# Attention phase: tensor-engine transposes for part of the normalised input, decay affine moved to GpSimd with delayed state stores, and retimed FFN start and tail

A Trainium2 kernel in raw Bass for eight cores, reviewed for correctness before it was run.

## The reference

~~~python
import numpy as np
import jax
import jax.numpy as jnp
def _softmax(x, axis=-1):
    return jax.nn.softmax(x, axis=axis)
def _gelu(x):
    return jax.nn.gelu(x, approximate=True)
def _silu(x):
    return jax.nn.silu(x)
def _sigmoid(x):
    return jax.nn.sigmoid(x)
def _layernorm(x, axis=-1, eps=1e-5):
    m = jnp.mean(x, axis=axis, keepdims=True)
    v = jnp.var(x, axis=axis, keepdims=True)
    return (x - m) / jnp.sqrt(v + eps)
def _scatter_add(tgt, idx, src, axis=0):
    return tgt.at[idx].add(src)
def _segment_sum(src, seg, n):
    return jax.ops.segment_sum(src, seg, n)
kernel_name = 'mk_prb_d1_jaxref_1024_896dfb'
def setup_inputs(seed: int = 0):
    np.random.seed(seed)
    _w = jnp.asarray
    def _L0_attn_setup():
        import jax, jax.numpy as jnp
        import numpy as np
        D_MODEL = 1024
        B, S = (4, 4096)
        def _linear_scan(x_scan, a):
            def combine(l, r):
                al, xl = l
                ar, xr = r
                return (al * ar, ar * xl + xr)
            _, h = jax.lax.associative_scan(combine, (a, x_scan), axis=1)
            return h
        key = jax.random.key(seed)
        ks = jax.random.split(key, 4)
        scale = 1.0 / np.sqrt(D_MODEL)
        return {'x': jax.random.normal(ks[0], (B, S, D_MODEL), dtype=jnp.float32), 'Wg': jax.random.normal(ks[1], (D_MODEL, D_MODEL), dtype=jnp.float32) * scale, 'bg': jnp.zeros((D_MODEL,), dtype=jnp.float32), 'Wv': jax.random.normal(ks[2], (D_MODEL, D_MODEL), dtype=jnp.float32) * scale, 'bv': jnp.zeros((D_MODEL,), dtype=jnp.float32), 'Wd': jax.random.normal(ks[3], (D_MODEL, D_MODEL), dtype=jnp.float32) * scale, 'bd': jnp.ones((D_MODEL,), dtype=jnp.float32)}
    _L0_attn_in = _L0_attn_setup()
    def _L0_ffn_setup():
        import jax, jax.numpy as jnp
        import numpy as np
        HIDDEN = 1024
        INNER = 4096
        def _weight_quant(w):
            scale = 1.0 / jnp.clip(jnp.mean(jnp.abs(w)), 1e-05)
            wq = jnp.clip(jnp.round(w * scale), -1.0, 1.0) / scale
            return w + jax.lax.stop_gradient(wq - w)
        def _act_quant(x):
            scale = 127.0 / jnp.clip(jnp.max(jnp.abs(x), axis=-1, keepdims=True), 1e-05)
            xq = jnp.clip(jnp.round(x * scale), -128.0, 127.0) / scale
            return x + jax.lax.stop_gradient(xq - x)
        def _bitlinear(x, w):
            return jnp.einsum('bsi,oi->bso', _act_quant(x), _weight_quant(w))
        key = jax.random.key(seed)
        k0, k1, k2, k3 = jax.random.split(key, 4)
        x = jax.random.normal(k0, (4, 2048, HIDDEN), dtype=jnp.float32)
        w_gate = jax.random.normal(k1, (INNER, HIDDEN), dtype=jnp.float32) / np.sqrt(HIDDEN)
        w_up = jax.random.normal(k2, (INNER, HIDDEN), dtype=jnp.float32) / np.sqrt(HIDDEN)
        w_down = jax.random.normal(k3, (HIDDEN, INNER), dtype=jnp.float32) / np.sqrt(INNER)
        return {'x': x, 'w_gate': w_gate, 'w_up': w_up, 'w_down': w_down}
    _L0_ffn_in = _L0_ffn_setup()
    _d = {
        "L0_attn_x": _L0_attn_in["x"],
        "L0_attn_Wg": _L0_attn_in["Wg"],
        "L0_attn_bg": _L0_attn_in["bg"],
        "L0_attn_Wv": _L0_attn_in["Wv"],
        "L0_attn_bv": _L0_attn_in["bv"],
        "L0_attn_Wd": _L0_attn_in["Wd"],
        "L0_attn_bd": _L0_attn_in["bd"],
        "L0_ffn_w_gate": _L0_ffn_in["w_gate"],
        "L0_ffn_w_up": _L0_ffn_in["w_up"],
        "L0_ffn_w_down": _L0_ffn_in["w_down"],
    }
    _x0 = _d["L0_attn_x"]
    _d["L0_attn_x"] = jax.random.normal(jax.random.fold_in(jax.random.key(seed), 1), (8, 4096, 1024), dtype=_x0.dtype)
    del _x0
    return _d
def reference(L0_attn_x, L0_attn_Wg, L0_attn_bg, L0_attn_Wv, L0_attn_bv, L0_attn_Wd, L0_attn_bd, L0_ffn_w_gate, L0_ffn_w_up, L0_ffn_w_down):
    def _L0_attn_ref(x, Wg, bg, Wv, bv, Wd, bd):
        import jax, jax.numpy as jnp
        import numpy as np
        D_MODEL = 1024
        B, S = (4, 4096)
        def _linear_scan(x_scan, a):
            def combine(l, r):
                al, xl = l
                ar, xr = r
                return (al * ar, ar * xl + xr)
            _, h = jax.lax.associative_scan(combine, (a, x_scan), axis=1)
            return h
        g = jnp.einsum('bsd,de->bse', x, Wg) + bg
        v = jnp.einsum('bsd,de->bse', x, Wv) + bv
        d = jnp.einsum('bsd,de->bse', x, Wd) + bd
        x_scan = jax.nn.sigmoid(g) * jnp.tanh(v)
        a = 0.001 + 0.998 * jax.nn.sigmoid(d)
        return _linear_scan(x_scan, a)
    def _L0_ffn_ref(x, w_gate, w_up, w_down):
        import jax, jax.numpy as jnp
        import numpy as np
        HIDDEN = 1024
        INNER = 4096
        def _weight_quant(w):
            scale = 1.0 / jnp.clip(jnp.mean(jnp.abs(w)), 1e-05)
            wq = jnp.clip(jnp.round(w * scale), -1.0, 1.0) / scale
            return w + jax.lax.stop_gradient(wq - w)
        def _act_quant(x):
            scale = 127.0 / jnp.clip(jnp.max(jnp.abs(x), axis=-1, keepdims=True), 1e-05)
            xq = jnp.clip(jnp.round(x * scale), -128.0, 127.0) / scale
            return x + jax.lax.stop_gradient(xq - x)
        def _bitlinear(x, w):
            return jnp.einsum('bsi,oi->bso', _act_quant(x), _weight_quant(w))
        gate = jax.nn.silu(_bitlinear(x, w_gate))
        up = _bitlinear(x, w_up)
        return _bitlinear(gate * up, w_down)
    x = L0_attn_x
    xn = _layernorm(x, axis=-1)
    x = x + _L0_attn_ref(xn, L0_attn_Wg, L0_attn_bg, L0_attn_Wv, L0_attn_bv, L0_attn_Wd, L0_attn_bd) + _L0_ffn_ref(xn, L0_ffn_w_gate, L0_ffn_w_up, L0_ffn_w_down)
    return x
~~~

## The kernel before

This version passed the check below.

~~~python
import numpy as np
import concourse.bass as bass
import concourse.mybir as mybir
from concourse.bass_utils import run_bass_kernel_spmd
from contextlib import ExitStack
F32 = mybir.dt.float32
BF16 = mybir.dt.bfloat16
FP8 = mybir.dt.float8e4
I32 = mybir.dt.int32
I16 = mybir.dt.int16
AF = mybir.ActivationFunctionType
OP = mybir.AluOpType
AX = mybir.AxisListType
MAGIC = 12582912.0
RSQRT_SEED = 1597463007.0
T_TOK = 4096
D = 1024
INNER = 4096
TB = 512
NB = T_TOK // TB
NT = T_TOK // 128
EPS = 1e-5
SB0 = 16512
A0 = SB0
B0 = A0 + 32768
C0 = B0 + 32768
D0 = C0 + 32768
E0 = D0 + 65536
class Sem:
    def __init__(self, name):
        self.name = name
        self.h = None
        self.n = 0
class Line:
    def __init__(self, sem):
        self.sem = sem
        self.code = []
        self.passed = {}
    def need(self, toks):
        for tok in toks:
            if tok is None:
                continue
            sem, val = tok
            if self.passed.get(sem.name, 0) < val:
                self.passed[sem.name] = val
                self.code.append(lambda e, _s=sem, _v=val: e.wait_ge(_s.h, _v))
    def do(self, build, *toks):
        self.need(toks)
        sem = self.sem
        sem.n += 1
        self.code.append(lambda e, _b=build, _s=sem: _b(e).then_inc(_s.h, 1))
        return (sem, sem.n)
    def plain(self, build, *toks):
        self.need(toks)
        self.code.append(lambda e, _b=build: _b(e))
    def dma(self, sem, build, *toks):
        self.need(toks)
        sem.n += 16
        self.code.append(lambda e, _b=build, _s=sem: _b(e).then_inc(_s.h, 16))
        return (sem, sem.n)
    def run(self, e):
        for f in self.code:
            f(e)
def build_program():
    nc = bass.Bass("TRN2", target_bir_lowering=False)
    d_x = nc.dram_tensor("x", [T_TOK, D], F32, kind="ExternalInput").ap()
    d_xT = nc.dram_tensor("xT", [NB, 8, 128, TB], F32, kind="ExternalInput").ap()
    d_wa = nc.dram_tensor("wattn", [24, 2, 128, 512], F32, kind="ExternalInput").ap()
    d_w = [nc.dram_tensor(n, [16, 4, 128, 512], F32, kind="ExternalInput").ap() for n in ("wgate", "wup", "wdown")]
    d_bias = nc.dram_tensor("biasT", [128, 24], F32, kind="ExternalInput").ap()
    d_cst = nc.dram_tensor("consts", [128, 4], F32, kind="ExternalInput").ap()
    d_ones = nc.dram_tensor("ones", [128, 128], F32, kind="ExternalInput").ap()
    d_out = nc.dram_tensor("out", [NB, 8, 128, TB], F32, kind="ExternalOutput").ap()
    d_dp = nc.dram_tensor("scr_dp", [NB, 4, 128], F32, kind="Internal").ap()
    d_hT = nc.dram_tensor("scr_hT", [NB, 8, 128, TB], F32, kind="Internal").ap()
    es = ExitStack()
    def at(name, shape, dt, off):
        return nc.alloc_sbuf_tensor_at(name, shape, dt, offset=off)
    with es:
        Wq = [at("Wgq", [128, 16384 * 2], FP8, A0), at("Wuq", [128, 16384 * 2], FP8, B0),
              at("Wdq", [128, 16384 * 2], FP8, C0)]
        wa_stage = [at(f"wast{j}", [128, 1024], F32, C0 + j * 4096) for j in range(8)]
        Wa = at("Wa", [128, 24 * 1024], BF16, D0)
        xnT = [at(f"xnT{j}", [128, 8, TB], BF16, D0 + 49152 + j * 8192) for j in range(2)]
        qT = [at(f"qT{j}", [128, 32, TB], BF16, D0 + j * 32768) for j in range(2)]
        o = E0
        xs_off = [o, o + 4096]
        o += 8192
        tr = [at(f"tr{j}", [128, 1024], BF16, o + j * 2048) for j in range(3)]
        o += 6144
        xqT_off = o
        xqT = [at(f"xqT{j}", [128, 8, 128], BF16, o + j * 2048) for j in range(2)]
        o += 4096
        hx = [at(f"hx{j}", [128, TB], F32, o + j * 2048) for j in range(4)]
        xt = hx[2:4]
        hx_off = o
        o += 8192
        bc_off = o
        bc = at("bc", [128, TB], F32, o)
        o += 2048
        H_off = o
        H = at("H", [128, INNER], F32, o)
        o += 16384
        xin = [at("xin0", [128, D], F32, xs_off[0]), at("xin1", [128, D], F32, xs_off[1]),
               at("xin2", [128, D], F32, H_off + 8192), at("xin3", [128, D], F32, H_off + 12288)]
        sg = [at("sg0", [128, TB], F32, H_off), at("sg1", [128, TB], F32, H_off + 2048)]
        th = [at("th0", [128, TB], F32, H_off + 4096), at("th1", [128, TB], F32, xqT_off + 2048)]
        sd = [at("sd0", [128, TB], F32, H_off + 6144), at("sd1", [128, TB], F32, bc_off)]
        slot_at = [C0 + j * 8192 for j in range(4)] + [B0 + j * 8192 for j in range(4)]
        slot_at += [D0 + 32768 + j * 8192 for j in range(4)]
        slot32 = [at(f"slot{j}", [128, 2048], F32, a) for j, a in enumerate(slot_at)]
        low16 = [t[:].bitcast(I16).rearrange("p (n two) -> p n two", two=2)[:, :, 0] for t in slot32]
        junk = [at("junk0", [128, 2048], FP8, xqT_off), at("junk1", [128, 2048], FP8, bc_off)]
        sm = {"o": o}
        def small(name, cols, dt=F32):
            t = at(name, [128, cols], dt, sm["o"])
            sm["o"] += -(-cols * 4 // 32) * 32
            return t
        ones = small("ones_sb", 128)
        dps = small("dps", NT)
        bias = small("bias", 24)
        cst = small("cst", 4)
        carry = small("carry", 8)
        mv = at("mv", [128, NT, 2], F32, sm["o"])
        sm["o"] += NT * 8
        rstd = small("rstd", NT)
        bn = at("bn", [128, 4, 12], F32, sm["o"])
        sm["o"] += 192
        ve = small("ve", 4)
        n1 = small("n1", 4)
        n2 = small("n2", 4)
        acc = small("acc", 48)
        wsc = small("wsc", 24)
        dx = small("dx", 4)
        q_s = small("q_s", 16)
        dpall = small("dpall", NT)
        assert sm["o"] <= 229344, sm["o"]
        pb = [nc.alloc_psum_tensor(f"pb{j}", [128, 512], F32) for j in range(8)]
        sems = {}
        def sem(name):
            s = Sem(name)
            s.h = es.enter_context(nc.semaphore(name))
            sems[name] = s
            return s
        G = sem("G")
        pe, dve, act = Line(sem("PE_s")), Line(sem("DVE_s")), Line(sem("ACT_s"))
        sp, pool = Line(None), Line(None)
        XL = [sem(f"XL{j}") for j in range(4)]
        WL = [sem(f"WL{j}") for j in range(8)]
        UL = [sem(f"UL{j}") for j in range(12)]
        TR = [sem(f"TR{j}") for j in range(3)]
        HS = [sem(f"HS{j}") for j in range(4)]
        HL = [sem(f"HL{j}") for j in range(2)]
        XT = [sem(f"XT{j}") for j in range(2)]
        OS = [sem(f"OS{j}") for j in range(2)]
        DP, BC = sem("DP"), sem("BC")
        C_MAGIC = cst[:, 0:1]
        C_NMAGIC1 = cst[:, 1:2]
        for dst, src in ((cst, d_cst), (bias, d_bias), (ones, d_ones)):
            act.dma(G, lambda e, o=dst, i=src: e.dma_start(out=o[:], in_=i))
        consts_in = (G, G.n)
        ring = {"n": 0, "free": [None, None, None]}
        pending = []
        def flush():
            while pending:
                pending.pop(0)()
        def turn(fill, out_ap, done, *out_free):
            j = ring["n"] % 3
            ring["n"] += 1
            full = fill(tr[j], ring["free"][j])
            def transpose():
                tok = sp.dma(TR[j], lambda e, o=out_ap, i=tr[j]: e.dma_start_transpose(o, i[:]),
                             full, *out_free)
                ring["free"][j] = tok
                done(tok)
            pending.append(transpose)
        x_free = [None] * 4
        x_full = {}
        xnT_full = {}
        xnT_free = {}
        def load_x(i, j):
            x_full[i] = sp.dma(XL[j], lambda e, o=xin[j], i_=d_x[i * 128:(i + 1) * 128, :]:
                               e.dma_start(out=o[:], in_=i_), x_free[j])
        bn_done = {}
        def stats(i, j):
            t = i % 4
            a = dve.do(lambda e, o=bn[:, t, 0:6], i_=xin[j][:, 0:512]: e.bn_stats(o, i_), x_full[i])
            b = dve.do(lambda e, o=bn[:, t, 6:12], i_=xin[j][:, 512:1024]: e.bn_stats(o, i_))
            bn_done[i] = dve.do(lambda e, o=mv[:, i, :], i_=bn[:, t, :]: e.bn_aggr(o, i_), a, b)
        rstd_done = {}
        def newton(b):
            var4 = mv[:, 4 * b:4 * b + 4, 1]
            y = rstd[:, 4 * b:4 * b + 4]
            yi = y.bitcast(I32)
            t = dve.do(lambda e: e.tensor_scalar(ve[:], var4, EPS, None, OP.add), bn_done[4 * b + 3])
            t = dve.do(lambda e: e.tensor_scalar(n1[:].bitcast(I32), ve[:].bitcast(I32), 1, None, OP.logical_shift_right), t)
            t = dve.do(lambda e: e.tensor_scalar(yi, n1[:].bitcast(I32), -1.0, RSQRT_SEED, OP.mult, OP.add), t)
            for _ in range(3):
                t = dve.do(lambda e: e.tensor_tensor(n1[:], y, y, OP.mult), t)
                t = dve.do(lambda e: e.scalar_tensor_tensor(n2[:], n1[:], -0.5, ve[:], OP.mult, OP.mult), t)
                t = dve.do(lambda e: e.scalar_tensor_tensor(y, n2[:], 1.5, y, OP.add, OP.mult), t)
            rstd_done[b] = t
        def norm(i, j):
            b, t = divmod(i, 4)
            def fill(tile, free):
                tok = dve.do(lambda e, o=tile, i_=xin[j], m=mv[:, i, 0:1], r=rstd[:, i:i + 1]:
                             e.tensor_scalar(o[:], i_[:], m, r, OP.subtract, OP.mult),
                             rstd_done[b], free)
                x_free[j] = tok
                return tok
            turn(fill, xnT[b % 2][:, :, t * 128:(t + 1) * 128], xnT_full.setdefault(b, []).append, xnT_free.get(b - 2))
        wa_full = {}
        wa_free = {}
        wa_cast = {}
        def load_wa(t):
            wa_full[t] = sp.dma(WL[t % 8], lambda e, o=wa_stage[t % 8], i_=d_wa[t]:
                                e.dma_start(out=o[:].rearrange("p (a c) -> p a c", a=2),
                                            in_=i_.rearrange("a p c -> p a c")), wa_free[t - 8] if t >= 8 else None)
        def cast_wa(t):
            m, mat = divmod(t, 3)
            dst, src = Wa[:, t * 1024:(t + 1) * 1024], wa_stage[t % 8]
            if mat == 0 or (mat == 2 and m % 2):
                tok = act.do(lambda e: e.activation(dst, src[:], AF.Copy, bias=0.0, scale=1.0), wa_full[t])
            else:
                tok = dve.do(lambda e: e.tensor_copy(dst, src[:]), wa_full[t])
            wa_free[t] = tok
            wa_cast[t] = tok
        plan = []
        def put(mat, second, u, slot, load=True, keep=False):
            plan.append((mat, second, u, slot, load, keep))
        for u in range(16):
            put(0, 0, u, (u + 4) % 8, keep=u >= 11)
        for u in range(4, 8):
            put(1, 0, u, (4, 5, 6, 4)[u - 4])
        for k in range(5):
            put(0, 1, 11 + k, (15 + k) % 8, load=False)
            put(1, 0, 8 + k, (5, 6, 7, 4, 5)[k])
        for k in range(3):
            put(0, 1, k, k)
            put(1, 0, 13 + k, (6, 7, 4)[k])
        put(0, 1, 3, 3)
        put(0, 1, 4, 0)
        put(1, 0, 2, 2, keep=True)
        put(0, 1, 5, 1)
        for u in (3, 0, 1):
            put(1, 0, u, u, keep=True)
        for k in range(5):
            put(0, 1, 6 + k, (5, 6, 7, 4, 5)[k])
        for u in (2, 3, 0, 1):
            put(1, 1, u, u, load=False)
        for u in range(4, 16):
            put(1, 1, u, (6, 7, 2, 3, 0, 1, 7, 2, 3, 0, 1, 2)[u - 4])
        for k, u in enumerate(range(6, 16)):
            put(2, 0, u, (0, 1, 2, 3, 8, 9, 10, 11, 0, 1)[k])
        for u in range(6):
            put(2, 0, u, (2, 3, 8, 9, 10, 11)[u], keep=True)
        for u in range(6):
            put(2, 1, u, (2, 3, 8, 9, 10, 11)[u], load=False)
        for u in range(6, 16):
            put(2, 1, u, u - 4 if u < 8 else 8 + u % 4)
        n_p1 = [max(v for v, p in enumerate(plan) if p[0] == mat and not p[1]) + 1 for mat in range(3)]
        v_full = {}
        v_done = {}
        slot_free = {}
        sc_done = {}
        wq_done = {0: {}, 1: {}, 2: {}}
        abs_done = {}
        junk_done = [None, None]
        nv = {"load": 0, "done": 0}
        def load_visit(v):
            mat, _, u, slot, _, _ = plan[v]
            v_full[slot] = sp.dma(UL[slot], lambda e: e.dma_start(
                out=slot32[slot][:].rearrange("p (a c) -> p a c", a=4), in_=d_w[mat][u].rearrange("a p c -> p a c")),
                                    *slot_free.get(slot, ()))
        def loads(last, most):
            n = 0
            while nv["load"] < min(last, len(plan)) and n < most:
                v = nv["load"]
                if plan[v][4]:
                    if any(plan[w][3] == plan[v][3] for w in range(min(nv["done"], v), v)):
                        return
                    load_visit(v)
                    n += 1
                nv["load"] += 1
        def visit(v):
            mat, second, u, slot, load, keep = plan[v]
            buf = slot32[slot]
            full = [v_full[slot]] + ([] if load else slot_free[slot])
            c = 8 * mat
            if not second:
                col = acc[:, mat * 16 + u:mat * 16 + u + 1]
                if keep:
                    out = junk[mat // 2][:]
                    tok = act.do(lambda e: e.activation(out, buf[:], AF.Abs, bias=0.0, scale=1.0, accum_out=col,
                                                        saturate=False),
                                 *full, last_scan["t"] if mat == 2 else None, junk_done[mat // 2])
                    junk_done[mat // 2] = tok
                else:
                    tok = act.do(lambda e: e.activation(buf[:], buf[:], AF.Abs, bias=0.0, scale=1.0, accum_out=col),
                                 *full)
                slot_free[slot] = [tok]
                abs_done[mat] = tok
                return
            dst = Wq[mat][:, u * 2048:(u + 1) * 2048]
            over = slot_free[u // 4 + (0 if mat == 2 else 4)] if mat else ()
            s = wsc[:, c:c + 1]
            if mat < 2 and u % (2 if mat == 0 else 4) == 0:
                tok = dve.do(lambda e: e.tensor_scalar(buf[:], buf[:], s, MAGIC, OP.mult, OP.add), *full, sc_done[mat])
            else:
                tok = act.do(lambda e: e.activation(buf[:], buf[:], AF.Identity, bias=C_MAGIC, scale=s),
                             *full, sc_done[mat])
            tok = dve.do(lambda e: e.tensor_scalar(dst, low16[slot], 1.0, -1.0, OP.min, OP.max, saturate=False),
                         tok, *over)
            slot_free[slot] = [tok]
            wq_done[mat][u] = tok
        def visits_to(n):
            while nv["done"] < n:
                mat, second = plan[nv["done"]][:2]
                if second and mat not in sc_done:
                    return
                loads(nv["done"] + 1, 9)
                visit(nv["done"])
                nv["done"] += 1
        misc_free = {"t": None}
        last_scan = {"t": None}
        def mean_sum(mat):
            return dve.do(lambda e, o=wsc[:, 8 * mat + 5:8 * mat + 6], i=acc[:, mat * 16:mat * 16 + 16]:
                          e.tensor_reduce(o, i, AX.X, OP.add), abs_done[mat])
        def mean_bcast(mat, tok):
            return pe.do(lambda e, r=wsc[:, 8 * mat + 5:8 * mat + 6]:
                         e.matmul(pb[7][:, 0:1], ones[:], r, start=True, stop=True), tok, misc_free["t"])
        def mean_scales(mat, tok):
            c = 8 * mat
            col = [wsc[:, c + k:c + k + 1] for k in range(6)]
            t = dve.do(lambda e: e.tensor_scalar(col[4], pb[7][:, 0:1], 1.0 / (D * INNER), EPS, OP.mult, OP.max), tok)
            misc_free["t"] = t
            t = dve.do(lambda e: e.reciprocal(col[0], col[4]), t)
            t = dve.do(lambda e: e.reciprocal(col[1], col[0]), t)
            t = dve.do(lambda e: e.tensor_scalar(col[2], col[1], 0.5, None, OP.mult), t)
            sc_done[mat] = dve.do(lambda e: e.tensor_scalar(col[3], col[1], -0.5, None, OP.mult), t)
        xq_full = {}
        xq_scale = {}
        xqT_free = {}
        def ffn_x1(i):
            x = xin[i % 2]
            t = dve.do(lambda e, m=mv[:, i, 0:1], r=rstd[:, i:i + 1]:
                       e.tensor_scalar(x[:], x[:], m, r, OP.subtract, OP.mult), x_full[i])
            t = dve.do(lambda e: e.tensor_reduce(q_s[:, 0:1], x[:], AX.X, OP.max, apply_absolute_value=True), t)
            xq_max[i] = dve.do(lambda e: e.tensor_scalar(q_s[:, 1:2], q_s[:, 0:1], EPS, 1.0 / 127.0, OP.max, OP.mult), t)
            ts = dve.do(lambda e: e.reciprocal(q_s[:, 2:3], q_s[:, 1:2]), xq_max[i])
            xq_round[i] = act.do(lambda e: e.activation(x[:], x[:], AF.Identity, bias=C_MAGIC, scale=q_s[:, 2:3]), ts)
        def ffn_dx(i):
            j = 2 * (i % 2)
            dve.do(lambda e, o=dx[:, j:j + 1], w=wsc[:, 1:2]: e.tensor_scalar(o, q_s[:, 1:2], w, None, OP.mult),
                   xq_max[i], sc_done[0], silu_done.get(i - 2))
            xq_scale[i] = dve.do(lambda e, o=dx[:, j + 1:j + 2], w=wsc[:, 9:10]:
                                 e.tensor_scalar(o, q_s[:, 1:2], w, None, OP.mult), sc_done[1])
        xq_max = {}
        xq_round = {}
        silu_done = {}
        def ffn_x2(i):
            j = i % 2
            def fill(tile, free):
                tok = dve.do(lambda e, o=tile: e.tensor_scalar(o[:], xin[j][:], -MAGIC, None, OP.add),
                             xq_round[i], free)
                x_free[j] = tok
                return tok
            free = junk_done[0] if i == 0 else last_scan["t"] if i == 1 else xqT_free[i - 2]
            turn(fill, xqT[j][:], lambda tok: xq_full.update({i: tok}), free)
        load_x_order = [(0, j) for j in range(4)]
        for i, j in load_x_order:
            load_x(j, j)
        n_wa = {"n": 0}
        def load_wa_to(n):
            while n_wa["n"] < min(n, 24):
                load_wa(n_wa["n"])
                n_wa["n"] += 1
        load_wa_to(8)
        act.need([consts_in])
        pe.need([consts_in])
        t0 = dve.do(lambda e: e.memset(carry[:], 0.0))
        carry_tok = [t0] * 8
        for j in range(4):
            stats(j, j)
        newton(0)
        for j in range(4):
            norm(j, j)
            flush()
        for t in range(6):
            cast_wa(t)
        bank_free = [None] * 8
        h_free = [None] * 4
        h_stored = {}
        scan_done = {}
        step_rel = {}
        mean_tok = {}
        for b in range(NB):
            for m in range(8):
                s = 8 * b + m
                bk = [(3 * s + mat) % 7 for mat in range(3)]
                if b == 0:
                    load_wa_to(8 + 3 * (m + 2))
                if s == 6:
                    for j in range(4):
                        slot_free[j] = [wa_free[16 + 2 * j], wa_free[17 + 2 * j]]
                if s >= 5:
                    loads(68, 2)
                flush()
                if b == 0 and m == 1:
                    for j in range(4):
                        load_x(4 + j, j)
                toks = []
                for mat in range(3):
                    t = 3 * m + mat
                    bank = pb[bk[mat]]
                    pe.need([bank_free[bk[mat]]])
                    if m == 0 and mat == 0:
                        pe.need(xnT_full[b])
                    if b == 0:
                        pe.need([wa_cast[t]])
                    for k in range(8):
                        def mm(e, l=Wa[:, t * 1024 + k * 128:t * 1024 + (k + 1) * 128],
                               r=xnT[b % 2][:, k, :], o=bank[:], k=k):
                            return e.matmul(o, l, r, start=(k == 0), stop=(k == 7))
                        if k < 7:
                            pe.plain(mm)
                        else:
                            toks.append(pe.do(mm))
                if m == 7:
                    xnT_free[b] = toks[2]
                p = s % 2
                fr = scan_done.get(s - 2)
                a1 = act.do(lambda e, o=sg[p], i=pb[bk[0]], c=bias[:, m:m + 1]:
                            e.activation(o[:], i[:], AF.Sigmoid, bias=c, scale=1.0), toks[0], fr)
                a2 = act.do(lambda e, o=th[p], i=pb[bk[1]], c=bias[:, 8 + m:9 + m]:
                            e.activation(o[:], i[:], AF.Tanh, bias=c, scale=1.0), toks[1])
                a3 = act.do(lambda e, o=sd[p], i=pb[bk[2]], c=bias[:, 16 + m:17 + m]:
                            e.activation(o[:], i[:], AF.Sigmoid, bias=c, scale=1.0), toks[2])
                bank_free[bk[0]], bank_free[bk[1]], bank_free[bk[2]] = a1, a2, a3
                a4 = act.do(lambda e, o=sd[p]: e.activation(o[:], o[:], AF.Copy, bias=0.001, scale=0.998), a3)
                hj = s % 4
                d1 = dve.do(lambda e, o=sg[p], i=th[p]: e.tensor_tensor(o[:], o[:], i[:], OP.mult), a2)
                d2 = dve.do(lambda e, o=hx[hj], a=sd[p], i=sg[p], c=carry[:, m:m + 1]:
                            e.tensor_tensor_scan(o[:], a[:], i[:], c, OP.mult, OP.add),
                            a4, d1, h_free[hj], carry_tok[m])
                scan_done[s] = d2
                carry_tok[m] = dve.do(lambda e, o=carry[:, m:m + 1], i=hx[hj][:, TB - 1:TB]:
                                      e.tensor_copy(o, i), d2)
                h_free[hj] = h_stored[(b, m)] = pool.dma(
                    HS[hj], lambda e, o=d_hT[b, m], i=hx[hj]: e.dma_start(out=o, in_=i[:]), carry_tok[m])
                if b == 0 and m < 6:
                    for t in range(3 * (m + 2), 3 * (m + 3)):
                        cast_wa(t)
                norms = [(2 * m - 6, 2 * m - 5) if m in (3, 4) else (), (m,) if m < 4 else ()][b > 0]
                new = [(2 * m - 12, 2 * m - 11) if m in (6, 7) else (), (m - 4,) if m > 3 else ()][b > 0]
                if b == 0 and m in (2, 3):
                    for j in (2 * m - 4, 2 * m - 3):
                        stats(4 + j, j)
                if b == 0 and m == 3:
                    newton(1)
                for j in norms:
                    if b + 1 < NB:
                        norm(4 * (b + 1) + j, j)
                    if b + 2 < NB or (b + 2 == NB and j < 2):
                        pending.append(lambda i=(4 * (b + 2) if b + 2 < NB else 0) + j, j=j: load_x(i, j))
                if b + 2 < NB:
                    for j in new:
                        stats(4 * (b + 2) + j, j)
                    if m == 7:
                        newton(b + 2)
                for mat in (0, 1):
                    if mat not in mean_tok and nv["done"] >= n_p1[mat]:
                        mean_tok[mat] = [s, mean_sum(mat)]
                    if mat in mean_tok and mat not in sc_done and s == mean_tok[mat][0] + 3:
                        mean_scales(mat, mean_bcast(mat, mean_tok[mat][1]))
                visits_to(max(0, s - 6) if s < 23 else (17, 18, 20)[s - 23] if s < 26 else
                          20 + (s - 25) * 28 // 21 if s < 47 else min(64, 2 + s))
                if s == 57:
                    ffn_x1(0)
                if s == 58:
                    ffn_x2(0)
                if s == 61:
                    ffn_dx(0)
        visits_to(64)
        flush()
        last_scan["t"] = carry_tok[7]
        attn_done = (pe.sem, pe.sem.n)
        q_done = {}
        stt_done = {}
        qT_full = {}
        down_done = {}
        bc_tok = {"full": None, "free": None}
        dp_done = {}
        def group(i, s, mat, bank):
            pe.need([bank_free[bank]])
            if s == 0:
                pe.need([xq_full[i]])
            if i == 0:
                pe.need([wq_done[mat][2 * s], wq_done[mat][2 * s + 1]])
            for k in range(8):
                def mm(e, l=xqT[i % 2][:, k, :], r=Wq[mat][:, (s * 8 + k) * 512:(s * 8 + k + 1) * 512],
                       o=pb[bank][:], k=k):
                    return e.matmul(o, l, r, start=(k == 0), stop=(k == 7))
                if k < 7:
                    pe.plain(mm)
            return pe.do(mm)
        def silu(i, s, bank, tok):
            free = q_done[(i - 1, s // 2, 1)] if i > 0 else last_scan["t"]
            c = dx[:, 2 * (i % 2):2 * (i % 2) + 1]
            bank_free[bank] = silu_done[(i, s)] = act.do(
                lambda e, o=H[:, s * 512:(s + 1) * 512], p=pb[bank]:
                e.activation(o, p[:], AF.Silu, bias=0.0, scale=c), tok, free, xq_scale[i])
            silu_done[i] = silu_done[(i, s)]
        def hidden(i, s, bank, tok):
            c = dx[:, 2 * (i % 2) + 1:2 * (i % 2) + 2]
            bank_free[bank] = stt_done[(i, s)] = dve.do(
                lambda e, o=H[:, s * 512:(s + 1) * 512], p=pb[bank]:
                e.scalar_tensor_tensor(o, p[:], c, o, OP.mult, OP.mult), silu_done[(i, s)], tok, xq_scale[i])
            if s == 4:
                dve.do(lambda e: e.tensor_reduce(q_s[:, 4:5], H[:, 0:2048], AX.X, OP.max,
                                                 apply_absolute_value=True), stt_done[(i, 3)])
            if s == 6:
                dve.do(lambda e: e.tensor_reduce(q_s[:, 5:6], H[:, 2048:3072], AX.X, OP.max,
                                                 apply_absolute_value=True), stt_done[(i, 5)])
        def quant_scales(i):
            dp = dpall[:, i:i + 1]
            t = dve.do(lambda e: e.tensor_reduce(q_s[:, 6:7], H[:, 3072:4096], AX.X, OP.max,
                                                 apply_absolute_value=True), stt_done[(i, 7)])
            t = dve.do(lambda e: e.tensor_reduce(q_s[:, 7:8], q_s[:, 4:7], AX.X, OP.max), t)
            dp_done[i] = dve.do(lambda e: e.tensor_scalar(dp, q_s[:, 7:8], EPS, 1.0 / 127.0, OP.max, OP.mult), t)
            return dve.do(lambda e: e.reciprocal(q_s[:, 8:9], dp), dp_done[i])
        def quant_round(i, pc, tok):
            hp = H[:, pc * 1024:(pc + 1) * 1024]
            q_done[(i, pc, 0)] = act.do(lambda e: e.activation(hp, hp, AF.Identity, bias=C_MAGIC, scale=q_s[:, 8:9]),
                                        tok)
        def quant_turn(i, pc):
            b, t = divmod(i, 4)
            hp = H[:, pc * 1024:(pc + 1) * 1024]
            def fill(tile, free):
                q_done[(i, pc, 1)] = dve.do(lambda e, o=tile: e.tensor_scalar(o[:], hp, -MAGIC, None, OP.add),
                                            q_done[(i, pc, 0)], free)
                return q_done[(i, pc, 1)]
            free = [down_done[(b - 2, 7)]] if b >= 2 else [attn_done] if b == 0 else slot_free[8 + pc]
            turn(fill, qT[b % 2][:, pc * 8:(pc + 1) * 8, t * 128:(t + 1) * 128], qT_full.setdefault(b, []).append, *free)
            flush()
        def quant(i, s):
            for pc in ((0, 1), (2,), (3,))[s]:
                quant_round(i, pc, qtok["t"] if pc == 0 else None)
            for pc in ((0, 1), (2,), (3,))[s]:
                quant_turn(i, pc)
        qtok = {"t": None}
        def down_scale(b):
            cols = slice(4 * b, 4 * b + 4)
            t = dve.do(lambda e, w=wsc[:, 17:18]: e.tensor_scalar(dps[:, cols], dpall[:, cols], w, None, OP.mult),
                       dp_done[4 * b + 3], sc_done[2])
            dp_stored[b] = pool.dma(DP, lambda e: e.dma_start(out=d_dp[b].rearrange("t p -> p t"), in_=dps[:, cols],
                                                              allow_slow_non_contiguous=True), t)
        def down_scale_in(b):
            row = d_dp[b].rearrange("(o t) p -> o (t p)", o=1).to_broadcast([128, TB])
            bc_tok["full"] = pool.dma(BC, lambda e: e.dma_start(out=bc[:], in_=row),
                                      dp_stored[b], bc_tok["free"], last_scan["t"], junk_done[1])
        dp_stored = {}
        hx_full = {}
        hx_free = [h_stored[(7, 4)], h_stored[(7, 5)]]
        xt_free = [h_stored[(7, 6)], h_stored[(7, 7)]]
        def load_hx(g):
            b, m = divmod(g, 8)
            j = g % 2
            t1 = pool.dma(HL[j], lambda e: e.dma_start(out=hx[j][:], in_=d_hT[b, m]), hx_free[j], h_stored[(b, m)])
            t2 = pool.dma(XT[j], lambda e: e.dma_start(out=xt[j][:], in_=d_xT[b, m]), xt_free[j])
            hx_full[g] = (t1, t2)
        def down(g, bank):
            b, m = divmod(g, 8)
            j = g % 2
            pe.need([bank_free[bank]])
            if m == 0:
                pe.need(qT_full[b])
            if g < 8:
                pe.need([wq_done[2][2 * m], wq_done[2][2 * m + 1]])
            for c in range(32):
                def mm(e, l=Wq[2][:, (m * 32 + c) * 128:(m * 32 + c + 1) * 128], r=qT[b % 2][:, c, :],
                       o=pb[bank][:], c=c):
                    return e.matmul(o, l, r, start=(c == 0), stop=(c == 31))
                if c < 31:
                    pe.plain(mm)
                else:
                    down_done[(b, m)] = pe.do(mm)
            a = dve.do(lambda e: e.tensor_tensor(hx[j][:], hx[j][:], xt[j][:], OP.add), *hx_full[g])
            t = dve.do(lambda e: e.tensor_tensor(xt[j][:], pb[bank][:], bc[:], OP.mult),
                       down_done[(b, m)], bc_tok["full"], a)
            bank_free[bank] = t
            bc_tok["free"] = t
            t = dve.do(lambda e: e.tensor_tensor(hx[j][:], hx[j][:], xt[j][:], OP.add), t)
            xt_free[j] = t
            hx_free[j] = pool.dma(OS[j], lambda e: e.dma_start(out=d_out[b, m], in_=hx[j][:]), t)
            if g + 2 < 64:
                load_hx(g + 2)
        place = {}
        for g in range(64):
            b, m = divmod(g, 8)
            if b == 0:
                place[5 * 8 + 5 + 3 * m] = g
            elif b < 6:
                place[4 * (b + 1) * 8 + 7 + 4 * m] = g
            elif b == 6 and m < 6:
                place[28 * 8 + 7 + 4 * m] = g
        bkn = {"n": 0}
        def next_bank():
            bkn["n"] += 1
            return bkn["n"] % 6
        for j in range(8, 12):
            slot_free[j] = [attn_done]
        load_hx(0)
        load_hx(1)
        for i in range(NT):
            if i + 2 < NT:
                load_x(i + 2, i % 2)
            for s in range(8):
                sl = 8 * i + s
                if sl < 40:
                    loads(len(plan), 2 if sl < 4 else 1)
                pg, pu = next_bank(), next_bank()
                g_tok = group(i, s, 0, pg)
                u_tok = group(i, s, 1, pu)
                if s < 3 and i > 0:
                    quant(i - 1, s)
                silu(i, s, pg, g_tok)
                hidden(i, s, pu, u_tok)
                if s == 7:
                    xqT_free[i] = u_tok
                    qtok["t"] = quant_scales(i)
                if i < NT - 1 and s == 2:
                    ffn_x1(i + 1)
                    ffn_dx(i + 1)
                if i < NT - 1 and s == 3:
                    ffn_x2(i + 1)
                    flush()
                if sl < 40:
                    visits_to(64 + max(0, sl) * 16 // 18 if sl < 19 else 80 + max(0, sl - 23))
                if sl == 20:
                    mw = mean_sum(2)
                if sl == 23:
                    mean_scales(2, mean_bcast(2, mw))
                if i == 4 and s == 7:
                    down_scale(0)
                    down_scale_in(0)
                if i >= 8 and i % 4 == 0 and s == 0:
                    down_scale(i // 4 - 1)
                if i >= 8 and i % 4 == 0 and s == 4:
                    down_scale_in(i // 4 - 1)
                if sl in place:
                    down(place[sl], 6)
        i = NT - 1
        down_scale(NB - 1)
        quant_round(i, 0, qtok["t"])
        for pc in range(1, 4):
            quant_round(i, pc, None)
        for pc in range(4):
            quant_turn(i, pc)
        down(54, 6)
        down(55, 0)
        down_scale_in(NB - 1)
        for m in range(8):
            down(56 + m, (1, 2, 3, 4, 5, 6, 0, 1)[m])
        for j in range(2):
            pool.need([(OS[j], OS[j].n)])
        block = es.enter_context(nc.Block())
        @block.sync
        def _(e):
            sp.run(e)
        @block.gpsimd
        def _(e):
            pool.run(e)
        @block.vector
        def _(e):
            dve.run(e)
        @block.scalar
        def _(e):
            act.run(e)
        @block.tensor
        def _(e):
            pe.run(e)
    return nc
_NC_CACHE = {}
def kernel(L0_attn_x, L0_attn_Wg, L0_attn_bg, L0_attn_Wv, L0_attn_bv,
           L0_attn_Wd, L0_attn_bd, L0_ffn_w_gate, L0_ffn_w_up, L0_ffn_w_down):
    f = np.float32
    x = np.ascontiguousarray(np.asarray(L0_attn_x, dtype=f))
    B = x.shape[0]
    wa = np.stack([np.asarray(w, f).reshape(8, 128, 8, 128) for w in (L0_attn_Wg, L0_attn_Wv, L0_attn_Wd)])
    wa = np.ascontiguousarray(wa.transpose(3, 0, 2, 1, 4)).reshape(24, 128, 2, 512)
    wa = np.ascontiguousarray(wa.transpose(0, 2, 1, 3))
    bias = np.concatenate([np.asarray(v, f).reshape(8, 128).T for v in (L0_attn_bg, L0_attn_bv, L0_attn_bd)], axis=1)
    def gate_up(w):
        w = np.asarray(w, f).reshape(8, 512, 2, 4, 128)
        return np.ascontiguousarray(w.transpose(0, 2, 3, 4, 1)).reshape(16, 4, 128, 512)
    wd = np.asarray(L0_ffn_w_down, f).reshape(8, 128, 2, 4, 4, 128)
    wd = np.ascontiguousarray(wd.transpose(0, 2, 3, 5, 4, 1)).reshape(16, 4, 128, 512)
    cst = np.zeros((128, 4), f)
    cst[:, 0] = MAGIC
    cst[:, 1] = -(MAGIC - 1.0)
    common = dict(wattn=wa, wgate=gate_up(L0_ffn_w_gate), wup=gate_up(L0_ffn_w_up), wdown=wd,
                  biasT=np.ascontiguousarray(bias), consts=cst, ones=np.ones((128, 128), f))
    if "nc" not in _NC_CACHE:
        _NC_CACHE["nc"] = build_program()
    nc = _NC_CACHE["nc"]
    in_maps = []
    for b in range(B):
        xT = np.ascontiguousarray(x[b].reshape(NB, TB, 8, 128).transpose(0, 2, 3, 1))
        in_maps.append(dict(x=np.ascontiguousarray(x[b]), xT=xT, **common))
    res = run_bass_kernel_spmd(nc, in_maps, core_ids=list(range(B)))
    outs = [np.asarray(r["out"], f).transpose(0, 3, 1, 2).reshape(T_TOK, D) for r in res.results]
    return np.stack(outs, axis=0)
~~~

## The change

The change shortens the start of the attention phase and relieves the DMA-transpose path. An identity matrix lets the tensor engine transpose all tiles of blocks 0 and 1 and the last two tiles of each later block through PSUM. The decay affine `0.998 * s + 0.001` moves from the scalar engine to GpSimd, and each scan store is issued one step later so that it does not hold up that affine. In the FFN, tile 1 is prepared earlier, weight loads are issued at a steadier rate, and one more down-projection group moves to the tail.

~~~diff
--- before.py
+++ after.py
@@ -68,8 +68,9 @@
     d_wa = nc.dram_tensor("wattn", [24, 2, 128, 512], F32, kind="ExternalInput").ap()
     d_w = [nc.dram_tensor(n, [16, 4, 128, 512], F32, kind="ExternalInput").ap() for n in ("wgate", "wup", "wdown")]
     d_bias = nc.dram_tensor("biasT", [128, 24], F32, kind="ExternalInput").ap()
     d_cst = nc.dram_tensor("consts", [128, 4], F32, kind="ExternalInput").ap()
+    d_ident = nc.dram_tensor("ident", [128, 128], F32, kind="ExternalInput").ap()
     d_ones = nc.dram_tensor("ones", [128, 128], F32, kind="ExternalInput").ap()
     d_out = nc.dram_tensor("out", [NB, 8, 128, TB], F32, kind="ExternalOutput").ap()
     d_dp = nc.dram_tensor("scr_dp", [NB, 4, 128], F32, kind="Internal").ap()
     d_hT = nc.dram_tensor("scr_hT", [NB, 8, 128, TB], F32, kind="Internal").ap()
@@ -116,8 +117,11 @@
             t = at(name, [128, cols], dt, sm["o"])
             sm["o"] += -(-cols * 4 // 32) * 32
             return t
         ones = small("ones_sb", 128)
+        ident = at("ident_sb", [128, 128], BF16, sm["o"])
+        sm["o"] += 256
+        ident32 = at("ident32", [128, 128], F32, H_off)
         dps = small("dps", NT)
         bias = small("bias", 24)
         cst = small("cst", 4)
         carry = small("carry", 8)
@@ -143,9 +147,9 @@
             sems[name] = s
             return s
         G = sem("G")
         pe, dve, act = Line(sem("PE_s")), Line(sem("DVE_s")), Line(sem("ACT_s"))
-        sp, pool = Line(None), Line(None)
+        sp, pool = Line(None), Line(sem("POOL_s"))
         XL = [sem(f"XL{j}") for j in range(4)]
         WL = [sem(f"WL{j}") for j in range(8)]
         UL = [sem(f"UL{j}") for j in range(12)]
         TR = [sem(f"TR{j}") for j in range(3)]
@@ -155,11 +159,13 @@
         OS = [sem(f"OS{j}") for j in range(2)]
         DP, BC = sem("DP"), sem("BC")
         C_MAGIC = cst[:, 0:1]
         C_NMAGIC1 = cst[:, 1:2]
-        for dst, src in ((cst, d_cst), (bias, d_bias), (ones, d_ones)):
+        for dst, src in ((ident32, d_ident), (cst, d_cst), (bias, d_bias), (ones, d_ones)):
             act.dma(G, lambda e, o=dst, i=src: e.dma_start(out=o[:], in_=i))
         consts_in = (G, G.n)
+        ident_in = dve.do(lambda e: e.tensor_copy(ident[:], ident32[:]), consts_in)
+        bank_free = [None] * 8
         ring = {"n": 0, "free": [None, None, None]}
         pending = []
         def flush():
             while pending:
@@ -208,8 +214,36 @@
                              rstd_done[b], free)
                 x_free[j] = tok
                 return tok
             turn(fill, xnT[b % 2][:, :, t * 128:(t + 1) * 128], xnT_full.setdefault(b, []).append, xnT_free.get(b - 2))
+        held = {}
+        def norm_held(i, j):
+            k = ring["n"] % 3
+            ring["n"] += 1
+            x_free[j] = dve.do(lambda e, o=tr[k], i_=xin[j], m=mv[:, i, 0:1], r=rstd[:, i:i + 1]:
+                               e.tensor_scalar(o[:], i_[:], m, r, OP.subtract, OP.mult),
+                               rstd_done[i // 4], ring["free"][k])
+            held[i] = (k, x_free[j])
+        def turn_half(i, hh, bank, line):
+            b, t = divmod(i, 4)
+            k, full = held[i]
+            pe.need([full, ident_in, bank_free[bank]])
+            for c in range(4):
+                def mm(e, o=pb[bank][:, c * 128:(c + 1) * 128], l=tr[k][:, (4 * hh + c) * 128:(4 * hh + c + 1) * 128]):
+                    return e.matmul(o, l, ident[:], start=True, stop=True)
+                if c < 3:
+                    pe.plain(mm)
+            tok = pe.do(mm)
+            if hh == 1:
+                ring["free"][k] = tok
+            dst = xnT[b % 2][:, 4 * hh:4 * hh + 4, t * 128:(t + 1) * 128]
+            src = pb[bank][:].rearrange("p (c n) -> p c n", c=4)
+            if line is act:
+                tok = act.do(lambda e: e.activation(dst, src, AF.Copy, bias=0.0, scale=1.0), tok, xnT_free.get(b - 2))
+            else:
+                tok = dve.do(lambda e: e.tensor_copy(dst, src), tok, xnT_free.get(b - 2))
+            bank_free[bank] = tok
+            xnT_full.setdefault(b, []).append(tok)
         wa_full = {}
         wa_free = {}
         wa_cast = {}
         def load_wa(t):
@@ -320,21 +354,20 @@
                     return
                 loads(nv["done"] + 1, 9)
                 visit(nv["done"])
                 nv["done"] += 1
-        misc_free = {"t": None}
         last_scan = {"t": None}
         def mean_sum(mat):
             return dve.do(lambda e, o=wsc[:, 8 * mat + 5:8 * mat + 6], i=acc[:, mat * 16:mat * 16 + 16]:
                           e.tensor_reduce(o, i, AX.X, OP.add), abs_done[mat])
         def mean_bcast(mat, tok):
             return pe.do(lambda e, r=wsc[:, 8 * mat + 5:8 * mat + 6]:
-                         e.matmul(pb[7][:, 0:1], ones[:], r, start=True, stop=True), tok, misc_free["t"])
+                         e.matmul(pb[7][:, 0:1], ones[:], r, start=True, stop=True), tok, bank_free[7])
         def mean_scales(mat, tok):
             c = 8 * mat
             col = [wsc[:, c + k:c + k + 1] for k in range(6)]
             t = dve.do(lambda e: e.tensor_scalar(col[4], pb[7][:, 0:1], 1.0 / (D * INNER), EPS, OP.mult, OP.max), tok)
-            misc_free["t"] = t
+            bank_free[7] = t
             t = dve.do(lambda e: e.reciprocal(col[0], col[4]), t)
             t = dve.do(lambda e: e.reciprocal(col[1], col[0]), t)
             t = dve.do(lambda e: e.tensor_scalar(col[2], col[1], 0.5, None, OP.mult), t)
             sc_done[mat] = dve.do(lambda e: e.tensor_scalar(col[3], col[1], -0.5, None, OP.mult), t)
@@ -383,18 +416,26 @@
         for j in range(4):
             stats(j, j)
         newton(0)
         for j in range(4):
-            norm(j, j)
-            flush()
+            norm_held(j, j)
+            turn_half(j, 0, 2 * j, act)
+            if j > 0:
+                turn_half(j - 1, 1, 2 * j - 1, dve)
+        turn_half(3, 1, 7, dve)
         for t in range(6):
             cast_wa(t)
-        bank_free = [None] * 8
         h_free = [None] * 4
         h_stored = {}
         scan_done = {}
         step_rel = {}
         mean_tok = {}
+        to_store = []
+        def store_h():
+            while to_store:
+                b, m, hj, tok = to_store.pop()
+                h_free[hj] = h_stored[(b, m)] = pool.dma(
+                    HS[hj], lambda e: e.dma_start(out=d_hT[b, m], in_=hx[hj][:]), tok)
         for b in range(NB):
             for m in range(8):
                 s = 8 * b + m
                 bk = [(3 * s + mat) % 7 for mat in range(3)]
@@ -414,8 +455,9 @@
                     t = 3 * m + mat
                     bank = pb[bk[mat]]
                     pe.need([bank_free[bk[mat]]])
                     if m == 0 and mat == 0:
+                        assert len(xnT_full[b]) == (8 if b < 2 else 6)
                         pe.need(xnT_full[b])
                     if b == 0:
                         pe.need([wa_cast[t]])
                     for k in range(8):
@@ -425,8 +467,12 @@
                         if k < 7:
                             pe.plain(mm)
                         else:
                             toks.append(pe.do(mm))
+                    if b == 0 and m > 3 and mat != 1:
+                        turn_half(4 + m - 4, mat // 2, 7, act)
+                if 0 < b < NB - 1 and 2 < m < 7:
+                    turn_half(4 * (b + 1) + 2 + (m - 3) // 2, (m - 3) % 2, 7, act)
                 if m == 7:
                     xnT_free[b] = toks[2]
                 p = s % 2
                 fr = scan_done.get(s - 2)
@@ -436,32 +482,32 @@
                             e.activation(o[:], i[:], AF.Tanh, bias=c, scale=1.0), toks[1])
                 a3 = act.do(lambda e, o=sd[p], i=pb[bk[2]], c=bias[:, 16 + m:17 + m]:
                             e.activation(o[:], i[:], AF.Sigmoid, bias=c, scale=1.0), toks[2])
                 bank_free[bk[0]], bank_free[bk[1]], bank_free[bk[2]] = a1, a2, a3
-                a4 = act.do(lambda e, o=sd[p]: e.activation(o[:], o[:], AF.Copy, bias=0.001, scale=0.998), a3)
+                a4 = pool.do(lambda e, o=sd[p]: e.tensor_scalar(o[:], o[:], 0.998, 0.001, OP.mult, OP.add), a3)
+                store_h()
                 hj = s % 4
                 d1 = dve.do(lambda e, o=sg[p], i=th[p]: e.tensor_tensor(o[:], o[:], i[:], OP.mult), a2)
                 d2 = dve.do(lambda e, o=hx[hj], a=sd[p], i=sg[p], c=carry[:, m:m + 1]:
                             e.tensor_tensor_scan(o[:], a[:], i[:], c, OP.mult, OP.add),
                             a4, d1, h_free[hj], carry_tok[m])
                 scan_done[s] = d2
                 carry_tok[m] = dve.do(lambda e, o=carry[:, m:m + 1], i=hx[hj][:, TB - 1:TB]:
                                       e.tensor_copy(o, i), d2)
-                h_free[hj] = h_stored[(b, m)] = pool.dma(
-                    HS[hj], lambda e, o=d_hT[b, m], i=hx[hj]: e.dma_start(out=o, in_=i[:]), carry_tok[m])
+                to_store.append((b, m, hj, carry_tok[m]))
                 if b == 0 and m < 6:
                     for t in range(3 * (m + 2), 3 * (m + 3)):
                         cast_wa(t)
-                norms = [(2 * m - 6, 2 * m - 5) if m in (3, 4) else (), (m,) if m < 4 else ()][b > 0]
+                norms = [((0, 1), (2,), (3,))[m - 3] if m in (3, 4, 5) else (), (m,) if m < 4 else ()][b > 0]
                 new = [(2 * m - 12, 2 * m - 11) if m in (6, 7) else (), (m - 4,) if m > 3 else ()][b > 0]
                 if b == 0 and m in (2, 3):
                     for j in (2 * m - 4, 2 * m - 3):
                         stats(4 + j, j)
                 if b == 0 and m == 3:
                     newton(1)
                 for j in norms:
                     if b + 1 < NB:
-                        norm(4 * (b + 1) + j, j)
+                        (norm_held if b == 0 or j > 1 else norm)(4 * (b + 1) + j, j)
                     if b + 2 < NB or (b + 2 == NB and j < 2):
                         pending.append(lambda i=(4 * (b + 2) if b + 2 < NB else 0) + j, j=j: load_x(i, j))
                 if b + 2 < NB:
                     for j in new:
@@ -481,8 +527,9 @@
                     ffn_x2(0)
                 if s == 61:
                     ffn_dx(0)
         visits_to(64)
+        store_h()
         flush()
         last_scan["t"] = carry_tok[7]
         attn_done = (pe.sem, pe.sem.n)
         q_done = {}
@@ -601,9 +648,9 @@
             if b == 0:
                 place[5 * 8 + 5 + 3 * m] = g
             elif b < 6:
                 place[4 * (b + 1) * 8 + 7 + 4 * m] = g
-            elif b == 6 and m < 6:
+            elif b == 6 and m < 5:
                 place[28 * 8 + 7 + 4 * m] = g
         bkn = {"n": 0}
         def next_bank():
             bkn["n"] += 1
@@ -617,9 +664,9 @@
                 load_x(i + 2, i % 2)
             for s in range(8):
                 sl = 8 * i + s
                 if sl < 40:
-                    loads(len(plan), 2 if sl < 4 else 1)
+                    loads(len(plan), 1)
                 pg, pu = next_bank(), next_bank()
                 g_tok = group(i, s, 0, pg)
                 u_tok = group(i, s, 1, pu)
                 if s < 3 and i > 0:
@@ -628,12 +675,12 @@
                 hidden(i, s, pu, u_tok)
                 if s == 7:
                     xqT_free[i] = u_tok
                     qtok["t"] = quant_scales(i)
-                if i < NT - 1 and s == 2:
+                if i < NT - 1 and s == (2 if i else 0):
                     ffn_x1(i + 1)
                     ffn_dx(i + 1)
-                if i < NT - 1 and s == 3:
+                if i < NT - 1 and s == (3 if i else 1):
                     ffn_x2(i + 1)
                     flush()
                 if sl < 40:
                     visits_to(64 + max(0, sl) * 16 // 18 if sl < 19 else 80 + max(0, sl - 23))
@@ -656,13 +703,14 @@
         for pc in range(1, 4):
             quant_round(i, pc, None)
         for pc in range(4):
             quant_turn(i, pc)
-        down(54, 6)
-        down(55, 0)
+        down(53, 6)
+        down(54, 0)
+        down(55, 1)
         down_scale_in(NB - 1)
         for m in range(8):
-            down(56 + m, (1, 2, 3, 4, 5, 6, 0, 1)[m])
+            down(56 + m, (2, 3, 4, 5, 6, 0, 1, 2)[m])
         for j in range(2):
             pool.need([(OS[j], OS[j].n)])
         block = es.enter_context(nc.Block())
         @block.sync
@@ -699,9 +747,9 @@
     cst = np.zeros((128, 4), f)
     cst[:, 0] = MAGIC
     cst[:, 1] = -(MAGIC - 1.0)
     common = dict(wattn=wa, wgate=gate_up(L0_ffn_w_gate), wup=gate_up(L0_ffn_w_up), wdown=wd,
-                  biasT=np.ascontiguousarray(bias), consts=cst, ones=np.ones((128, 128), f))
+                  biasT=np.ascontiguousarray(bias), consts=cst, ident=np.eye(128, dtype=f), ones=np.ones((128, 128), f))
     if "nc" not in _NC_CACHE:
         _NC_CACHE["nc"] = build_program()
     nc = _NC_CACHE["nc"]
     in_maps = []
~~~

## The check

The check is the build for the chip, then a run in the instruction-level simulator with its race detector on. The run must end, and the outputs must be finite and agree with the reference within bounds. The ways it can end:

A. it passes
B. a data race: two accesses to the same memory (SBUF, PSUM or DRAM) that nothing orders, a PSUM bank conflict among them
C. a semaphore race: a wait that different increments can meet, or an increment or clear that is not ordered with a wait and can change what the wait sees
D. deadlock or hang: instructions wait on each other for ever, whether the build finds the cycle, the simulator stops, or the run times out
E. NaN or inf turns up in an output or on the way
F. wrong values: finite, but they differ from the reference by more than the check allows
G. a read of memory that was never written or still holds another tile's data, or an access out of bounds
H. the build refuses the kernel: no space, an operand or instruction that the hardware rules do not allow, or a check of the builder such as low-precision accumulation
I. the chip stops the program with an error

## The review, before the run

**Transpose ring.** This area deserves the least trust, because `norm_held` reads `ring["free"][k]` when the code is emitted and `turn_half` replaces it only at `hh == 1`.
- Prologue: tiles 0–3 take slots 0, 1, 2, 0. Tile 3 reuses slot 0 after `turn_half(0, 1, ...)` has been emitted.
- Block 0: tiles 4–7 take slots 1, 2, 0, 1. Tile 7 is normalised at the end of m=5, after `turn_half(4, 1)` at m=4.
- Later blocks: the user three places back is j=1, 2 or 3 of the previous block, or j=0 of the same block. A held j=3 is released at m=6 (tile 7 at m=7 of block 0). A DMA-transposed j=0 is released by the `flush()` at m=1, and j=3 is normalised at m=3.

No stale token is picked up. A `TR[k]` value is always awaited by the vector engine before slot `k` is filled again.

**Token counts.** Blocks 0 and 1 append 4×2 = 8 tokens. Later blocks append 2 DMA tokens plus 2×2 copies, giving 6, so the new assert holds. `held[i]` exists before each use: tile 4(b+1)+2 is held at m=2 and turned at m=3 and 4; tile +3 is held at m=3 and turned at m=5 and 6. Block 7 makes no turns.

**Layout.** `matmul(o, tr chunk, ident)` gives `tr.T`, so `out[p, tok] = xn[tok, (4*hh+c)*128+p]`. That matches `xnT[p, k, tok]` and the row order of `Wa`. The bf16 values pass through fp32 PSUM exactly.

**PSUM.** Four `start=True` products share a bank in disjoint columns. The Trainium skill's "PSUM — Partial Sum Buffer" says a start clears bits, not data, and that four packed transposes are fine because nothing accumulates. Prologue banks 0–7 pass to the main loop through `bank_free`, now initialised earlier. Bank 7 is shared by the turns and `mean_bcast`. Both wait on `bank_free[7]`, and `mean_scales` updates it, so no write overlaps a read.

**`xnT` reuse.** Copies into block b+1 wait on `xnT_free.get(b - 1)`, the last matmul of the earlier user. DMA and copy halves cover different token columns.

**Identity staging.** `ident32` overlays `sg[0]`. The first writer of `sg[0]` is `a1` at s=0, which waits on PE. PE has waited on `ident_in`, and `ident_in` waits for G = 4×16 = 64. The small tensors end at 227648, below 229344.

**GpSimd affine.** `a4` waits on `a3`, and the scan waits on `a4` through `POOL_s`. `a3` of s+2 follows `scan_done[s]` in scalar-engine order. `bc` and `junk[1]`, which overlay `sd[1]`, wait on `last_scan`. All operands are SBUF fp32, so GpSimd's lack of PSUM access is not touched.

**Delayed store.** `store_h()` at step s emits the store of s-1, so `h_free[hj]` for s-4 is set before the scan at s. Each call pops exactly one entry, so its closure keeps the right `b, m, hj`. The final `store_h()` fills `h_stored[(7, 7)]` before `xt_free` reads it.

**Retimed FFN.** `ffn_x1(1)` at slot 0 rewrites `q_s[:, 2:3]` after `ffn_x2(0)` has waited on `xq_round[0]`. `ffn_dx(1)` writes `dx[:, 2:4]`, which has no earlier reader. `xqT[1]` waits on `last_scan`, which covers `th[1]`. One load per slot cannot starve a visit, because `visits_to` calls `loads(nv["done"] + 1, 9)`.

**Tail.** Block 6 now places m=0..4, and 53, 54 and 55 follow in order with their `hx` loads already issued. `down_scale_in(7)` waits on the `bc` read of 55. Bank 2 is reused at m=7 behind `bank_free`.

**Deadlock.** Every wait names a token emitted earlier, and each engine runs in emission order, so no cycle can form.

**Left over.** How the simulator treats the packed starts, and builder acceptance of GpSimd `tensor_scalar`, are small risks.

A 88%, B 4%, C 1%, D 1%, E 1%, F 2%, G 1%, H 2%, I 0%.

Forecast: A

## The result

The version passed the check. It also gave the right result on a Trainium2 chip.

## Why

The version passed the check and also gave the right result on a Trainium2 chip. No run with a part left out is shown, so the slips below are read from the code and marked not run.

**Bank 7.** It now has two users: the held turns, emptied by the scalar engine (by the vector engine for the one in the prologue), and `mean_bcast`, read by the vector engine. Both start from `bank_free[7]`, and `mean_scales` ends its read with `bank_free[7] = t`.
- The first 16 visits are all first-pass gate visits, so `n_p1[0]` is 16. `visits_to(max(0, s - 6))` reaches 16 at s = 22. `mean_tok[0]` is made at s = 23, and `mean_scales(0, ...)` is emitted at s = 26, which is b = 3, m = 2.
- The next turn is at s = 27, m = 3. Its PE instruction waits on the vector engine's read through `bank_free[7]`.
- With the old `misc_free["t"]` kept, that turn would have waited only on the scalar copy from s = 22. Its `full` token comes from a `norm_held` emitted before `mean_scales`. Nothing would then order the vector engine's read against the new matmul, a race on bank 7 (not run).

**Ring slots.** `norm_held` takes `ring["free"][k]` at emission, while `turn_half` replaces it only at `hh == 1`. The second half of each tile must therefore be emitted before the slot's next fill.
- The tightest case in block 0 is tile 7. It takes slot 1 at the end of m = 5, after tile 4 gave it up at m = 4.
- In the prologue, tile 3 takes slot 0 after `turn_half(j - 1, 1, 2 * j - 1, dve)` was emitted with j = 1.
- Filling tile 7 before m = 4 would have picked up an older token, and the vector engine could have overwritten rows that PE still had to read (not run).

**Transposed values.** `e.matmul(o, l, ident[:], start=True, stop=True)` gives the transpose of a bf16 chunk as fp32. Multiplying by 1 and adding zeros keeps each value, so the copy back to bf16 loses nothing. The four products use disjoint columns, and each is a whole group. A later start clears written bits in the bank but not the data, as the Trainium skill's page "PSUM — Partial Sum Buffer" states.

**Completeness of `xnT`.** PE waits on every token in `xnT_full[b]` at m = 0. The count is 8 for blocks 0 and 1, and 2 + 4 = 6 afterwards. The line `assert len(xnT_full[b]) == (8 if b < 2 else 6)` checks this at build. A turn emitted after that point would have stopped the build there.

**Affine on GpSimd.** `a4` waits on `a3`, and the scan waits on `a4`. `a3` two steps later writes the same `sd[p]`. It stands behind `a1` on the scalar engine, which waits on `fr = scan_done.get(s - 2)`. `Line(sem("POOL_s"))` is needed because `do` increments `self.sem`.

**Delayed stores.** The store of step s-1 is emitted at step s, so `h_free[hj]` is current when the scan reuses that buffer four steps later. The lambda in `store_h` binds `b`, `m` and `hj` late. This is right only because no call pops more than one entry. With two entries in one call, both stores would have used the values of the last one popped (not run).

**Identity staging.** `ident32` occupies the first 512 bytes of `sg[0]`. The first write of `sg[0]` waits on a PE token, and PE has already waited on `ident_in`.

**Tail.** Block 6 places g = 48 to 52, and the tail runs 53, 54, 55. The order of `down` and of its `load_hx(g + 2)` calls stays unbroken.

The evidence does not settle which of these waits is needed in practice, nor whether the change made the kernel faster.

## On a chip

A simulator pass with the race detector checks the orders that the semaphores enforce, but not the real timing of GpSimd, the scalar engine and the DMAs. Here a chip run also gave the right result, though other timings on a chip are not shown. That PSUM collisions raise an error and that written bits persist from an earlier kernel rests on the skill's PSUM page; that every group begins with `start` rests on the code.

## The review in hindsight

The review was right. The deciding steps were the slot count over the three-deep ring and the line on bank 7: "Both wait on `bank_free[7]`, and `mean_scales` updates it, so no write overlaps a read." The first closes stale tokens by listing the previous user of each slot. The second closes the PSUM bank that the turns share with `mean_bcast`.

The closure in `store_h` was also closed for the right reason: "Each call pops exactly one entry". Strictly, the first call, at s = 0, pops none; what matters is that no call pops more than one.

The bank 7 line could have been worked out with a step number. The mean at s = 26 and the turn at s = 27 are adjacent, which shows that the shared token carries weight there. The two leftovers, packed starts and `tensor_scalar` on GpSimd, were settled by the build and the runs.

## What to carry to other kernels

When a PSUM bank or staging buffer gains a second user, check that both users read and update the same free token, and find the trip where they stand closest together. Where a free token is read at emission and replaced later, list each slot's previous user and confirm that its release is emitted before the next fill. When work is queued to be emitted later, check which values the deferred closure binds and that the new token exists before its first reader.
